# A change to a kernel

A Trainium2 kernel in raw Bass. Each change is traced through the code before it is run; then its result is given, and at the end why.

## The inputs

From the reference program:

~~~python
kernel_name = 'mk_seq_postln_d1_jaxref_r4_2e080e'
_drawn_inputs = setup_inputs
def setup_inputs(seed: int=0):
    np.random.seed(seed)
    _w = jnp.asarray
    def _L0_attn_setup():
        import jax, jax.numpy as jnp
        import numpy as np
        D_MODEL = 512
        N_HEADS = 16
        HEAD_DIM = D_MODEL // N_HEADS
        LN_EPS = 1e-06
        NEG_INF = float('-inf')
        def _layernorm_scale_only(x, scale):
            mean = jnp.mean(x, axis=-1, keepdims=True)
            var = jnp.var(x, axis=-1, keepdims=True)
            return (x - mean) * jax.lax.rsqrt(var + LN_EPS) * scale
        key = jax.random.key(seed)
        ks = jax.random.split(key, 4)
        B, S = (2, 512)
        x = jax.random.normal(ks[0], (B, S, D_MODEL), dtype=jnp.float32)
        Wqkv = jax.random.normal(ks[1], (D_MODEL, 3 * D_MODEL), dtype=jnp.float32) * 0.02
        q_ln_scale = jnp.ones((D_MODEL,), dtype=jnp.float32)
        k_ln_scale = jnp.ones((D_MODEL,), dtype=jnp.float32)
        out_W = jax.random.normal(ks[2], (D_MODEL, D_MODEL), dtype=jnp.float32) * 0.02
        return {'x': x, 'Wqkv': Wqkv, 'q_ln_scale': q_ln_scale, 'k_ln_scale': k_ln_scale, 'out_W': out_W}
    _L0_attn_in = _L0_attn_setup()
    def _L0_ffn_setup():
        import jax, jax.numpy as jnp
        import numpy as np
        ZERO_POINT = 128.0
        def _dequant(wq, scale):
            return (wq.astype(jnp.float32) - ZERO_POINT) * scale[:, None]
        key = jax.random.key(seed)
        ks = jax.random.split(key, 7)
        H, I = (512, 2048)
        B, S = (2, 512)
        hidden_state = jax.random.normal(ks[0], (B, S, H), dtype=jnp.float32)
        gate_w = jax.random.randint(ks[1], (I, H), 0, 64, dtype=jnp.int32)
        up_w = jax.random.randint(ks[2], (I, H), 0, 64, dtype=jnp.int32)
        down_w = jax.random.randint(ks[3], (H, I), 0, 64, dtype=jnp.int32)
        gate_scale = jax.random.uniform(ks[4], (I,), dtype=jnp.float32) * 0.02
        up_scale = jax.random.uniform(ks[5], (I,), dtype=jnp.float32) * 0.02
        down_scale = jax.random.uniform(ks[6], (H,), dtype=jnp.float32) * 0.02
        return {'hidden_state': hidden_state, 'gate_w': gate_w, 'gate_scale': gate_scale, 'up_w': up_w, 'up_scale': up_scale, 'down_w': down_w, 'down_scale': down_scale}
    _L0_ffn_in = _L0_ffn_setup()
    _d = {'L0_attn_x': _L0_attn_in['x'], 'L0_attn_Wqkv': _L0_attn_in['Wqkv'], 'L0_attn_q_ln_scale': _L0_attn_in['q_ln_scale'], 'L0_attn_k_ln_scale': _L0_attn_in['k_ln_scale'], 'L0_attn_out_W': _L0_attn_in['out_W'], 'L0_ffn_gate_w': _L0_ffn_in['gate_w'], 'L0_ffn_gate_scale': _L0_ffn_in['gate_scale'], 'L0_ffn_up_w': _L0_ffn_in['up_w'], 'L0_ffn_up_scale': _L0_ffn_in['up_scale'], 'L0_ffn_down_w': _L0_ffn_in['down_w'], 'L0_ffn_down_scale': _L0_ffn_in['down_scale']}
    _x0 = _d['L0_attn_x']
    _d['L0_attn_x'] = jax.random.normal(jax.random.fold_in(jax.random.key(seed), 1), (1, 4096, 512), dtype=_x0.dtype)
    del _x0
    return _d
def setup_inputs(seed=0):
    import zlib
    import numpy as np
    out = dict(_drawn_inputs(seed))
    spreads = {'L0_attn_q_ln_scale': (1.0, 0.6), 'L0_attn_k_ln_scale': (1.0, 0.6)}
    factors = {}
    for name, (base, spread) in spreads.items():
        noise = np.random.default_rng([zlib.crc32(name.encode()), seed]).standard_normal(out[name].shape)
        drawn = base * np.exp(spread * noise) if base else spread * noise
        out[name] = jnp.asarray(drawn.astype(out[name].dtype))
    for name, factor in factors.items():
        out[name] = (out[name] * factor).astype(out[name].dtype)
    return out
~~~

## The kernel

This version passes the check below. Parts that the changes do not touch are left out, as marked.

~~~python
from contextlib import ExitStack
import concourse.bass as bass
from concourse import mybir
F32 = mybir.dt.float32
F32R = mybir.dt.float32r
BF16 = mybir.dt.bfloat16
I32 = mybir.dt.int32
ALU = mybir.AluOpType
ACT = mybir.ActivationFunctionType
AX = mybir.AxisListType
P = 128
KIB = 1024
# ... lines 13 to 15 left out
HD = D // HEADS
INNER = 2048
CH = 512
NCH = S // CH
ST = CH // P
DC = D // P
HG = P // HD
NG = HEADS // HG
IC = INNER // P
KB = S // P
# ... lines 26 to 30 left out
ROWS = 3 * HD + 2
AHEAD = 3
def over_chunks(engine, body):
    body(0, -1, 0, False, True, 0)
    with engine.Fori(0, NCH // 2 - 1) as i:
        body(i * 2 + 1, i * 2, 1, True, True, i)
        body(i * 2 + 2, i * 2 + 1, 0, True, True, i + 1)
    body(NCH - 1, NCH - 2, 1, True, False, NCH // 2 - 1)
def key_load(sp, dr, keep, g, j, s):
    for r, src in enumerate(("k_hi", "k_lo", "k_hi")):
        sp.dma_start(keep["keys"][r * HD:(r + 1) * HD, j, :, :].bitcast(F32),
                     dr[src].rearrange("(g h r) s -> g r h s", h=HG, r=HD)[bass.ds(g, 1), :, :, j * CH:(j + 1) * CH]
                     .rearrange("g r h s -> (g r) h s")).then_inc(s, 16)
def one_load(sp, dr, keep, j, s):
    sp.dma_start(keep["keys"][3 * HD:ROWS, j, :, :].bitcast(F32), dr["one_rows"].rearrange("a (h s) -> a h s", h=HG)).then_inc(s, 16)
def query_load(sp, dr, keep, g, ch, b, s):
    for r, src in enumerate(("q_hi", "q_hi", "q_lo")):
        sp.dma_start(keep["queries"][r * HD:(r + 1) * HD, b, :, :].bitcast(F32),
                     dr[src].rearrange("(g h r) s -> g r h s", h=HG, r=HD)[bass.ds(g, 1), :, :, ch * CH:(ch + 1) * CH]
                     .rearrange("g r h s -> (g r) h s")).then_inc(s, 16)
    sp.dma_start(keep["queries"][3 * HD:ROWS, b, :, :].bitcast(F32),
                 dr["shift"].rearrange("a (g h) s -> a g h s", h=HG)[:, bass.ds(g, 1), :, ch * CH:(ch + 1) * CH]
                 .rearrange("a g h s -> a (g h) s")).then_inc(s, 16)
def value_load(sp, dr, to, g, j, s):
    sp.dma_start(to, dr["v"].rearrange("(b p) (g d) -> p b g d", p=P, d=P)[:, j * ST:(j + 1) * ST, bass.ds(g, 1), :]
                 .rearrange("p b g d -> p b (g d)")).then_inc(s, 16)
HALF = 2
# ... lines 58 to 60 left out
def ctx_load(sp, dr, keep, n, h):
    sp.dma_start(keep["cp_lo"][:, h, :, :].bitcast(F32),
                 dr["ctx"].rearrange("(g r) s -> r g s", r=P)[:, :, bass.ds(n * CH + h * HC, HC)]).then_inc(keep["ctx_in"][h], 16)
# ... lines 64 to 66 left out
def inv_load(sp, dr, keep, n):
    for h in range(HG):
        sp.dma_start(keep["y_raw"][h * HD:(h + 1) * HD, :, :],
                     dr["inverse"].rearrange("n (g h) s -> n h g s", h=HG)[bass.ds(n, 1), h, :, :]
                     .to_broadcast([HD, NG, CH])).then_inc(keep["inv_ready"], 16)
def weight_load(sp, dr, keep, to, j):
    sp.dma_start(to.bitcast(F32), dr["wq"].rearrange("(b t) p d -> b p t d", t=ST)[j]).then_inc(keep["weights_in"][j], 16)
def store_chunk(sp, dr, keep, g, ch):
    sp.wait_ge(keep["sums_taken"], NCH * g + ch + 2)
    sp.nop(nofuse=True)
# ... lines 77 to 79 left out
    sp.nop(nofuse=True)
    sp.dma_start(dr["ctx"].rearrange("(g r) s -> g r s", r=P)[bass.ds(g, 1), :, ch * CH:(ch + 1) * CH]
                 .rearrange("g r s -> (g r) s"), keep["ctx_out"][:, ch % 2, :]).then_inc(keep["ctx_stored"][ch % 2], 16)
def context(dve, keep, n, h):
# ... lines 84 to 86 left out
    if h == 0:
        dve.wait_ge(keep["inv_ready"], 16 * HG * n + 16 * HG)
# ... lines 89 to 94 left out
def project(nc, io, dr, keep):
    ACCS = 4
    SQUARES = 6
    WARM = 20
    NU, NJ = 3 * ST, 2 * DC
# ... lines 100 to 103 left out
    def plan(before, after):
        units = usual if after else final
        jobs = [[] for _ in units]
# ... lines 107 to 113 left out
    with ExitStack() as c:
        sb = lambda n, s, d=F32: c.enter_context(nc.sbuf_tensor(n, s, d))
        at = lambda n, s, offset, d=F32: nc.alloc_sbuf_tensor_at(n, s, d, offset=offset)
        sem = lambda n: c.enter_context(nc.semaphore(n))
# ... lines 118 to 149 left out
        fill_at = (nc.sbuf_base + 31) // 32 * 32
        zeros = sb("zeros", [P, 2 * HEADS * S // P // 4])
        one_fill = sb("one_fill", [2 * HG, CH])
        sb("squares_end", [P, (SQUARES * CH // 2 - 3 * CH // 2)])
        squares = at("squares", [P, SQUARES, CH], fill_at, BF16)
        whole = keep["whole"]
        turn = [c.enter_context(nc.psum_tensor(f"turn{i}", [P, 512], F32)) for i in range(2)]
        acc = [c.enter_context(nc.psum_tensor(f"acc{i}", [P, 512], F32)) for i in range(ACCS)]
        norms = [c.enter_context(nc.psum_tensor(f"norms_{n}", [P, 512], F32)) for n in "qk"]
        x_in = [sem(f"x_in{dc}") for dc in range(DC)]
        x_high = sem("x_high")
        x_low = sem("x_low")
        wqkv_in = [keep["weights_in"][3 * dc:3 * dc + 3] for dc in range(DC)]
        w_high_done = sem("w_high_done")
# ... lines 164 to 169 left out
        high_done = sem("high_done")
        low_done = sem("low_done")
        acc_full = sem("acc_full")
        v_taken = sem("v_taken")
# ... lines 174 to 177 left out
        qk_normed = sem("qk_normed")
# ... lines 179 to 181 left out
        parts_stored, zero_stored = keep["parts_stored"], keep["zero_stored"]
# ... lines 183 to 191 left out
        wq_stored = keep["wq_stored"]
# ... lines 193 to 197 left out
        def parts(own, i):
            return (x_hi[:, 0, i, :], x_lo[:, 0, i, :]) if spare(own, i) else (part_hi[:, i % 4, :], part_lo[:, i % 4, :])
# ... lines 200 to 204 left out
        def _(sp):
            def load_x(n, dc):
                sp.dma_start(x_raw[:, dc, :], xs[dc][:, bass.ds(n * CH, CH)]).then_inc(x_in[dc], 16)
# ... lines 208 to 217 left out
            sp.dma_start(dr["one_rows"].rearrange("a (h s) -> (a h) s", h=HG), one_fill[:]).then_inc(zero_stored, 16)
            sp.dma_start(ow_raw[:], io["out_w"].rearrange("(g r) e -> r g e", r=P)).then_inc(ow_in, 16)
            for s_, k in ((parts_stored, 32), (v_stored, 16), (wq_stored, 16)):
                for one in s_:
                    sp.sem_inc(one, k)
# ... lines 223 to 225 left out
            def store_float(n, e):
                sp.dma_start(dr["wq"][bass.ds(n * WT + e, 1)].rearrange("a p x -> (a p) x"), wq_f[:, e % 2, :])\
                  .then_inc(wq_stored[e % 2], 16)
            load_int(0, 0)
            load_int(0, 1)
            def body(n, c, par, before, after, half):
                for dc in range(DC if after else 0):
                    sp.wait_ge(x_low, DC * n + dc + 1)
                    sp.nop(nofuse=True)
                    load_x(n + 1, dc)
                for u, ((st, m), jobs) in enumerate(plan(before, after)):
                    if m == 2:
                        sp.wait_ge(v_taken, ST * n + st + 1)
                        sp.nop(nofuse=True)
                        sp.dma_start(dr["v"].rearrange("(t p) d -> t p d", p=P)[bass.ds(n * ST + st, 1)].rearrange("t p d -> (t p) d"),
                                     v_rows(after, st)).then_inc(v_stored[st % 2], 16)
                    for own, i in jobs:
                        o = n if own else c
                        sp.wait_ge(high_done, NJ * o + i + 1 + 2)
                        sp.nop(nofuse=True)
# ... lines 246 to 252 stand in the diff
                        e = u // 2
                        sp.wait_ge(floated, WT * n + e + 1)
                        sp.nop(nofuse=True)
                        store_float(n, e)
                        if after or e + 2 < WT:
                            load_int(n, e + 2)
                    if not after and u in (1, 3, 5):
                        ahead(u // 2)
            def ahead(j):
                if j == 0:
                    sp.wait_ge(w_low_done, 3 * DC)
                    sp.nop(nofuse=True)
                    sp.wait_ge(zero_stored, 80)
                    sp.nop(nofuse=True)
                    for one in parts_stored:
                        sp.wait_ge(one, 32 + 64 * AHEAD)
                        sp.nop(nofuse=True)
                    for one in v_stored:
                        sp.wait_ge(one, 16 + 32)
                        sp.nop(nofuse=True)
                    sp.wait_ge(fin_pool, 1 + NG)
                    sp.nop(nofuse=True)
                key_load(sp, dr, keep, 0, j, keep["k_in"][j])
                one_load(sp, dr, keep, j, keep["k_in"][j])
                if j == 0:
                    query_load(sp, dr, keep, 0, 0, 0, keep["q_in"][0])
                    value_load(sp, dr, keep["first_values"][:], 0, 0, keep["v_in"][0])
            over_chunks(sp, body)
        @block.gpsimd
        def _(pool):
            pool.memset(ident[:], 0.0).then_inc(fin_pool, 1)
            pool.wait_ge(fin_pool, 1)
            pool.affine_select(out=ident[:], in_=ident[:], compare_op=ALU.not_equal, fill=1.0, base=0,
                               pattern=[[-1, P]], channel_multiplier=1).then_inc(ident_ready, 1)
# ... lines 287 to 297 left out
            with pool.Fori(1, NCH) as n:
# ... lines 299 to 302 left out
        def _(pe):
            pe.sem_inc(high_done, 2)
            pe.sem_inc(low_done, 2)
            def wait_bank(n, c, units, u):
# ... lines 307 to 313 left out
                if m == 2:
                    pe.wait_ge(v_taken, ST * n + st + 1)
                else:
                    pe.wait_ge(qk_normed, 2 * ST * n + 2 * st + m + 1)
# ... lines 318 to 331 left out
            def job(o, par, i):
                pe.wait_ge(high_done, NJ * o + i + 1)
                pe.wait_ge(low_done, NJ * o + i + 1)
                pe.wait_ge(qk_normed, 2 * ST * o + 2 * ST)
# ... lines 336 to 339 left out
            def norm(o, i):
                pe.wait_ge(sq_ready, NJ * o + DC * i + DC)
                pe.wait_ge(norms_read, 2 * o + i + 1)
                for g in range(DC):
                    own = slice(g * HD, (g + 1) * HD)
                    ins = pe.matmul(norms[i][own, :], select[:], squares[:, (DC * i + g) % SQUARES, :], start=True, stop=True)
                ins.then_inc(norms_done, 1)
            def body(n, c, par, before, after, half):
                steps = plan(before, after)
                units = [x for x, _ in steps]
                due = []
                for u, (_, jobs) in enumerate(steps):
                    if before or u >= ACCS:
                        unit(n, c, par, units, u)
                    elif u == 0:
                        for dc in range(DC):
                            pe.wait_ge(x_low, dc + 1)
                            for a, (st, m) in enumerate(units[:ACCS]):
                                pe.wait_ge(w_low_done, 3 * dc + (m if st == 0 else 2) + 1)
                                ins = product(acc[a], par, st, m, dc)
                                if dc == DC - 1:
                                    ins.then_inc(acc_full, 1)
                    for own, i in jobs:
                        o = n if own else c
                        job(o, par if own else 1 - par, i)
                        if due:
                            norm(*due.pop(0))
                        if i % DC == DC - 1:
                            due.append((o, i // DC))
                    if not jobs and due:
                        norm(*due.pop(0))
                while due:
                    norm(*due.pop(0))
# ... lines 373 to 375 left out
            pe.wait_ge(dconst, 3)
            over_chunks(pe, body)
            pe.wait_ge(fin, 3)
# ... lines 379 to 384 stand in the diff
                act.wait_ge(x_in[dc], 16 * n + 16)
                act.activation(x_hi[:, par, dc, :], x_raw[:, dc, :], ACT.Copy).then_inc(x_high, 1)
            for dc in range(DC):
# ... lines 388 to 394 left out
            act.sem_inc(norms_done, 2)
            def square(own, o, i):
                act.wait_ge(turned, NJ * o + i + 1)
                b = turn[i % 2]
                if not spare(own, i):
                    act.wait_ge(parts_stored[i % 4], 64 * o + 32 * (i // 4) + (0 if own else 32))
# ... lines 401 to 403 left out
            def high(own, i):
                g = i % DC
                b = turn[i % 2]
                act.activation(parts(own, i)[0], b[:], ACT.Copy, scale=scales[:, i // DC, g:g + 1]).then_inc(high_done, 1)
            def take_v(n, u, st, after):
                act.wait_ge(acc_full, NU * n + u + 1)
                if after:
                    act.wait_ge(v_stored[st % 2], 32 * n + 16 * (st // 2) + 16)
                act.activation(v_rows(after, st), bank(n, u)[:], ACT.Copy).then_inc(v_taken, 1)
            def turn_float(n, e):
                b = e % 2
                act.wait_ge(int_in[b], 16 * (WT // 2) * n + 16 * (e // 2) + 16)
                act.wait_ge(wq_stored[b], 16 * (WT // 2) * n + 16 * (e // 2) + 16)
                act.wait_ge(whole_done, WT * n + e + 1)
                act.activation(wq_f[:, b, :], wq_int[:, b, :], ACT.Copy, bias=-ZERO_POINT).then_inc(floated, 1)
            def body(n, c, par, before, after, half):
                for u, ((st, m), jobs) in enumerate(plan(before, after)):
                    if not before and u == 4:
                        act.wait_ge(ow_in, 16)
                        act.activation(ow_hi[:], ow_raw[:], ACT.Copy).then_inc(ow_high, 1)
                    if m == 1 and after and st in x_parts:
                        if before and st == 0:
                            act.wait_ge(acc_full, NU * n)
                        for dc in x_parts[st]:
                            high_x(n + 1, 1 - par, dc)
                    if not after and u == NU - 1:
                        for own, i in jobs:
                            square(own, n, i)
# ... lines 432 to 437 stand in the diff
                    for own, i in jobs:
                        square(own, n if own else c, i)
                        high(own, i)
                    if u % 2 == 0:
                        turn_float(n, u // 2)
            over_chunks(act, body)
        @block.vector
        def _(dve):
# ... lines 446 to 475 left out
            dve.sem_inc(norms_read, 2)
            def low(own, o, i):
                g = i % DC
                hi, lo = parts(own, i)
                dve.wait_ge(high_done, NJ * o + i + 1 + 2)
                dve.scalar_tensor_tensor(lo, turn[i % 2][:], scales[:, i // DC, g:g + 1], hi.bitcast(F32), ALU.mult, ALU.subtract)\
                   .then_inc(low_done, 1)
            def measure(n, u, st, i):
                dve.wait_ge(acc_full, NU * n + u + 1)
# ... lines 485 to 491 left out
            def apply(n, par, u, st, i):
                dve.wait_ge(rstd_ready, 2 * ST * n + 2 * st + i + 1)
                dve.tensor_scalar(normed[:, par, i, st, :], bank(n, u)[:], mv[:, i, 0:1], rstd[:, i:i + 1],
                                  ALU.subtract, ALU.mult).then_inc(qk_normed, 1)
# ... lines 496 to 501 left out
            def body(n, c, par, before, after, half):
# ... lines 503 to 544 left out
def attend(nc, io, dr, keep, block):
# ... lines 546 to 548 left out
    RING = 3
# ... lines 550 to 556 left out
    NS = len(steps)
    first = [next(t for t in range(NS) if steps[t][0] == ch) for ch in range(NCH)]
    last = [x - 1 for x in first[1:] + [NS]]
    key_end = [max(t for t in range(NS) if steps[t][1] // ST == j) for j in range(NCH)]
    q_buffer = [0, 1, 2, 0, 1, 0, 1, 2]
    q_chunks = [[ch for ch in range(NCH) if q_buffer[ch] == b] for b in range(3)]
    Q_CREDIT = 2 * (NS - last[q_chunks[0][-1]])
    V_CREDIT = NS - first[NCH - 1]
# ... lines 565 to 590 left out
    with ExitStack() as c:
        sb = lambda n, s, d=F32: c.enter_context(nc.sbuf_tensor(n, s, d))
        sem = lambda n: c.enter_context(nc.semaphore(n))
        keys, queries = keep["keys"], keep["queries"]
        values = sb("values", [P, KB - ST, P])
        probs = sb("probs", [P, PB, HG, CH])
        total = sb("total", [P, 2, HG, CH])
        ones = sb("ones", [P, HD])
        ctx_out, sums_out = keep["ctx_out"], keep["sums_out"]
# ... lines 600 to 606 stand in the diff
        ones_ready = sem("ones_ready")
        scored = sem("scored")
        exped = sem("exped")
        masked = sem("masked")
        valued = sem("valued")
# ... lines 612 to 630 left out
        NU = len(units)
# ... lines 632 to 649 left out
        def stored(sp, chunks):
            for one in keep["parts_stored"]:
                sp.wait_ge(one, 64 * chunks)
            sp.wait_ge(keep["spare_stored"], 32 * DC)
            for one in keep["v_stored"]:
                sp.wait_ge(one, 16 + 32 * chunks)
        def sp_general(sp):
            stored(sp, NCH)
            for j in range(AHEAD):
                sp.wait_ge(k_in[j], 64)
            sp.wait_ge(q_in[0], 64)
            for j in range(AHEAD, NCH):
                one_load(sp, dr, keep, j, g_in)
            with sp.Fori(0, NG) as g:
                sp.wait_ge(g_split, g + 1)
                sp.nop(nofuse=True)
                for j in range(NCH):
                    key_load(sp, dr, keep, g, j, g_in)
                for ch in range(NCH):
                    done = [u for u, x in enumerate(units) if x[0] < ch]
                    if ch:
                        sp.wait_ge(g_scored, NU * g + len(done))
                        sp.nop(nofuse=True)
                    query_load(sp, dr, keep, g, ch, 0, g_in)
                sp.wait_ge(g_split, g + 2)
                sp.nop(nofuse=True)
                for a, part in ((0, g_hi), (1, g_lo)):
                    sp.dma_start(dr["shift"].rearrange("a (g h) (t q) -> a g (h t) q", h=HG, q=P)[a][bass.ds(g, 1)]
                                 .rearrange("g x q -> (g x) q"), part.bitcast(F32)).then_inc(g_out, 16)
                sp.wait_ge(g_out, 32 * g + 32)
                sp.nop(nofuse=True)
# ... lines 681 to 686 stand in the diff
                    if kind == "q":
                        mine = q_chunks[q_buffer[j]]
                        end = last[mine[mine.index(j) - 1]] + 1 - (NS if j == mine[0] else 0)
                        sp.wait_ge(scored, 2 * NS * g + 2 * end + Q_CREDIT)
# ... lines 691 to 713 stand in the diff
                    load("kv", 0)
                    load("q", 1)
                    for j in range(1, NCH):
                        load("kv", j)
                    store_chunk(sp, dr, keep, before, NCH - 1)
                for ch in range(2, NCH):
                    if before is not None or ch > 2:
                        load("q", ch)
                    store_chunk(sp, dr, keep, g, ch - 2)
                sp.wait_ge(ctx_stored[0], 32 * (NCH // 2) * g + 64)
                sp.nop(nofuse=True)
                sp.dma_start(flat[:], dr["sums"].rearrange("n (g h) (u s) -> n g h u s", h=HG, s=FLAT)[0, bass.ds(g, 1)]
                             .rearrange("g h u s -> (g h u) s")).then_inc(flat_in, 16)
                if g == NG - 1:
                    sp.wait_ge(scored, 2 * NS * g + 2 * (last[NCH - 2] + 1) + Q_CREDIT)
# ... lines 729 to 747 left out
            sp.wait_ge(scored, 2 * NS * (NG - 1) + 2 * (key_end[NCH - 1] + 1) + Q_CREDIT)
            sp.nop(nofuse=True)
            inv_load(sp, dr, keep, 0)
            for b in range(2):
                sp.wait_ge(keep["wq_stored"][b], 16 * (3 * IC // 2) + 16)
            for j in range(FRONT):
                sp.wait_ge(scored, 2 * NS * (NG - 1) + 2 * (key_end[j] + 1) + Q_CREDIT)
                sp.nop(nofuse=True)
                weight_load(sp, dr, keep, keep["w_front"][:, j * ST:(j + 1) * ST, :], j)
        def pool_attention(pool, general):
# ... lines 758 to 772 left out
            for g in range(NG):
                for t in range(NS):
                    if diagonal(t):
                        pool.wait_ge(exped, 2 * NS * g + 2 * t + 2 + RING)
                        view = probs[:, t % PB, :, cut(t):cut(t) + P]
                        pool.nop(nofuse=True)
                        pool.affine_select(out=view, in_=view, compare_op=ALU.is_ge, fill=0.0, base=0,
                                           pattern=[[0, HG], [1, P]], channel_multiplier=-1).then_inc(masked, 1)
        def pe_attention(pe, general):
            if general:
                pe.sem_inc(g_read, 2)
                with pe.Fori(0, NG) as g:
                    for u, (ch, h, qt, kc) in enumerate(units):
                        if (h, qt, kc) == (0, 0, 0):
                            pe.wait_ge(g_in, 16 * (NCH - AHEAD) + 16 * ((3 + 1) * NCH + 3 * NCH) * g + 16 * (3 * NCH + 4 * (ch + 1)))
                        pe.wait_ge(g_read, NU * g + u + 1)
                        pe.matmul(score[u % 2][:, 0, :], queries[0:ROWS, 0, h, qt * P:(qt + 1) * P],
                                  keys[0:ROWS, kc, h, :], start=True, stop=True).then_inc(g_scored, 1)
                    pe.wait_ge(g_ident, 2)
                    pe.wait_ge(g_top, len(edges) * (g + 1))
# ... lines 793 to 799 stand in the diff
                t, p = divmod(u, 2)
                ch, kb = steps[t]
                if p == 0 and t in first:
                    mine = q_chunks[q_buffer[ch]]
                    pe.wait_ge(q_in[q_buffer[ch]], 64 * len(mine) * g + 64 * (mine.index(ch) + 1))
                if p == 0 and kb == ST * ch:
                    pe.wait_ge(k_in[ch], 48 * g + 64)
                pe.wait_ge(exped, 2 * NS * g + u + 1)
                for i in range(2):
                    h = 2 * p + i
                    ins = pe.matmul(score[u % RING][:, i, cut(t):], keys[0:ROWS, kb // ST, h, kb % ST * P:(kb % ST + 1) * P],
                                    queries[0:ROWS, q_buffer[ch], h, cut(t):], start=True, stop=True)
                ins.then_inc(scored, 1)
            def weigh(g, t):
                ch, kb = steps[t]
                pe.wait_ge(exped, 2 * NS * g + 2 * t + 2 + RING)
                if diagonal(t):
                    pe.wait_ge(masked, NM * g + masks_before(t) + 1)
                if kb == ST * ch:
                    pe.wait_ge(v_in[ch], 16 * g + 16)
# ... lines 820 to 832 left out
                ins.then_inc(valued, 1)
            def group(g, before, after):
                done = early
                for t in range(NS):
                    for u in range(done, scored_before[t]):
                        if u < 2 * NS:
                            scores(g, u)
                        elif after:
                            scores(g + 1, u - 2 * NS)
                    done = scored_before[t]
                    weigh(g, t)
                    if t - TOTAL_LAG in last:
                        sum_total(pe, g, last.index(t - TOTAL_LAG))
# ... lines 846 to 852 stand in the diff
                group(g, g - 1 if g else None, g < NG - 1)
        def act_attention(act, general):
            if general:
                with act.Fori(0, NG) as g:
                    for e, u in enumerate(edges):
                        act.wait_ge(g_scored, NU * g + u + 1)
                        if e >= 2:
                            act.wait_ge(g_top, len(edges) * g + e - 1)
                        act.activation(g_copy[:, e % 2, :], score[u % 2][:, 0, :], ACT.Copy).then_inc(g_copied, 1)
            act.sem_inc(exped, RING)
            def take_ctx(g, ch):
                act.wait_ge(valued, NS * g + last[ch] + 1 + V_CREDIT)
                act.wait_ge(ctx_stored[ch % 2], 32 * (NCH // 2) * g + 32 * (ch // 2) + 32)
                act.activation(ctx_out[:, ch % 2, :], ctx[:], ACT.Copy).then_inc(ctx_taken, 1)
            def group(g, before):
                for t in range(NS):
                    act.wait_ge(valued, NS * g + t - PB + 1 + V_CREDIT)
                    act.wait_ge(added, NA * g + adds_before(t - PB + 1) + A_CREDIT)
                    for p in range(2):
                        u = 2 * t + p
                        act.wait_ge(scored, 2 * NS * g + u + 1 + Q_CREDIT)
# ... lines 874 to 883 left out
        def dve_attention(dve, general):
            dve.memset(ones[:], 1.0).then_inc(ones_ready, 1)
            dve.sem_inc(g_split, 1)
            if general:
                with dve.Fori(0, NG) as g:
                    for u, (ch, h, qt, kc) in enumerate(units):
                        if kc == 0 and u:
                            dve.wait_ge(g_top, len(edges) * g + sum(x < u for x in edges))
                        if kc < ch:
                            dve.wait_ge(g_scored, NU * g + u + 1)
                            dve.tensor_reduce(g_part[:, kc:kc + 1], score[u % 2][:, 0, :], AX.X, ALU.max).then_inc(g_read, 1)
                        else:
# ... lines 896 to 898 left out
                            dve.wait_ge(g_read, NU * g + u + 1 + 2)
# ... lines 900 to 902 left out
                    dve.tensor_scalar(g_full, score[2][:, 0, 0:P], -1.0, None, ALU.mult).then_inc(g_ident, 1)
# ... lines 904 to 907 left out
            dve.sem_inc(added, A_CREDIT)
            dve.sem_inc(ctx_taken, 1)
            dve.sem_inc(sums_taken, 1)
            dve.sem_inc(inverse_stored, 16)
            for b in range(2):
                dve.sem_inc(ctx_stored[b], 32)
# ... lines 914 to 917 left out
            for g in range(NG):
                for t in range(NS):
                    ch, kb = steps[t]
                    if not by_pe(t) and (place(t) or not ch):
                        dve.wait_ge(exped, 2 * NS * g + 2 * t + 2 + RING)
# ... lines 923 to 938 left out
                        dve.reciprocal(flat_inv[:], flat[:]).then_inc(inverted, 1)
                    if t - TOTAL_LAG - 1 in last:
                        take_sums(g, last.index(t - TOTAL_LAG - 1))
# ... lines 942 to 948 stand in the diff
                                            ("t", 0), ("ic", 14), ("t", 1), ("ic", 15)]
    short = [x for x in full if x[0] == "ic"]
    NJ, NHEAD = len(full), HALF
    FREE = 2
    with ExitStack() as c:
        sb = lambda n, s, d=F32: c.enter_context(nc.sbuf_tensor(n, s, d))
        sem = lambda n: c.enter_context(nc.semaphore(n))
        at = lambda n, s, offset, d=F32: nc.alloc_sbuf_tensor_at(n, s, d, offset=offset)
        w_front = keep["w_front"]
        w_back = sb("w_back", [P, 3 * IC - FRONT * ST, D], F32R)
        ow_hi, ow_lo = keep["ow_hi"], keep["ow_lo"]
        xt_hi = sb("xt_hi", [P, 2, DC, CH], F32R)
        xt_lo = sb("xt_lo", [P, 2, DC, CH], F32R)
# ... lines 962 to 1009 left out
        measured = [sem(f"measured{k}") for k in range(2)]
        averaged = [sem(f"averaged{k}") for k in range(2)]
# ... lines 1012 to 1018 stand in the diff
        def t_end(n):
            return NHEAD if isinstance(n, int) and n == 0 else start(n - 1) + full.index(("t", 1)) + 1
# ... lines 1021 to 1027 left out
        FLAT = CH * HEADS // P
# ... lines 1029 to 1031 left out
        def sp_forward(sp):
# ... lines 1033 to 1045 left out
            def body(n, c, par, before, after, pairs):
                if after:
                    for h in range(2):
                        sp.wait_ge(half_used, HALF * (n + 1) + h + 1)
                        ctx_load(sp, dr, keep, n + 1, h)
                        x_load(sp, io, keep, n + 1, h)
                    if before:
                        sp.wait_ge(summed[1], ST * n)
                    else:
                        sp.wait_ge(inv_stored, 16)
                        sp.wait_ge(c_ready, HALF)
                    sp.nop(nofuse=True)
                    inv_load(sp, dr, keep, n + 1)
                if before:
                    for st in range(ST):
                        store(n - 1, 1 - par, st)
# ... lines 1062 to 1064 left out
        def pool_forward(pool):
# ... lines 1066 to 1074 left out
            def body(n, c, par, before, after, pairs):
                if before:
                    for st in range(ST):
                        root(1, n - 1, st)
                if after:
                    for st in range(ST):
                        root(0, n + 1, st)
# ... lines 1082 to 1097 left out
        def pe_forward(pe):
# ... lines 1099 to 1113 left out
            def head():
# ... lines 1115 to 1117 left out
                def turn(st):
# ... lines 1119 to 1124 left out
                pe.sem_inc(slot_free, FREE)
# ... lines 1126 to 1143 left out
            def program(v):
# ... lines 1145 to 1171 left out
                def down(n, i, first_chunk):
                    pe.wait_ge(h_ready, IC * n + i + 1 + 2)
# ... lines 1174 to 1180 left out
                def body(n, c, par, before, after, pairs):
                    for pos, (kind, i) in enumerate(full if after else short):
                        j = start(n) + pos
                        if kind == "o":
                            project_out(j, pos, n + 1, i)
                        elif kind == "t":
                            transpose(j, pos, n + 1, 1 - par, i)
                        else:
                            gate_up(j, pos, n, par, i, not before)
                            if i:
                                down(n, i - 1, not before)
                            elif before:
                                down(n - 1, IC - 1, False)
# ... lines 1194 to 1196 left out
                pe.wait_ge(h_ready, IC * (NCH - 1) + i + 1 + 2)
# ... lines 1198 to 1205 left out
        def act_forward(act):
# ... lines 1207 to 1218 left out
            def take_y(n):
                act.wait_ge(downed, IC * (n + 1))
# ... lines 1221 to 1223 left out
            def body(n, c, par, before, after, pairs):
                for pos, (kind, i) in enumerate(full if after else short):
                    j = start(n) + pos
                    if before and pos == 1:
                        take_y(n - 1)
                    if kind == "t":
                        high(j, pos, n + 1, 1 - par, i)
                    elif kind == "ic":
                        act.wait_ge(slot_full, j + 1)
                        act.wait_ge(h_ready, IC * n + i + 1)
                        act.activation(hidden[:, i % 2, :], slot[pos % 2][0][:], ACT.Silu,
                                       scale=gate_scale[:, i:i + 1]).then_inc(gated, 1)
# ... lines 1236 to 1247 left out
        def dve_forward(dve):
# ... lines 1249 to 1263 left out
            def residual(j, pos, n, par, h, stored):
                dve.wait_ge(slot_full, j + 1)
                if h == 0:
                    dve.wait_ge(out_stored[par], stored)
# ... lines 1268 to 1272 left out
                dve.sem_inc(slot_free, 1)
                dve.sem_inc(half_used, 1)
# ... lines 1275 to 1301 left out
            def body(n, c, par, before, after, pairs):
                waiting = []
                for pos, (kind, i) in enumerate(full if after else short):
                    j = start(n) + pos
                    if kind == "o":
                        if not before and i == 0:
                            dve.wait_ge(inv_stored, 16)
                        residual(j, pos, n + 1, 1 - par, i, 16 * ST * (pairs + par + 1))
                        waiting += [(0, n + 1, 1 - par, i * HALF + q) for q in range(HALF)]
                    elif kind == "t":
                        low(j, pos, n + 1, 1 - par, i)
                    else:
                        make_hidden(j, pos, n, i)
                        for w in waiting:
                            norm_end(*w)
                        waiting = []
                        if before and 1 <= i <= ST:
                            add_y(n - 1, 1 - par, i - 1)
                            waiting = [(1, n - 1, 1 - par, i - 1)]
                        if after and i in (7, 9):
                            context(dve, keep, n + 1, i // 9)
# ... lines 1323 to 1328 left out
            def head_scale(st):
                h, rows = st // HALF, slice(st % HALF * P, (st % HALF + 1) * P)
                dve.wait_ge(keep["ctx_in"][h], 16)
                dve.wait_ge(keep["inv_ready"], 16 * HG)
# ... lines 1333 to 1346 left out
            dve.sem_inc(half_used, 2)
            dve.sem_inc(h_ready, 2)
            for b in range(2):
                dve.sem_inc(out_stored[b], 16 * ST)
            dve.sem_inc(keep["c_scaled"], HALF)
            dve.sem_inc(keep["c_high"], HALF)
# ... lines 1353 to 1359 left out
            dve.sem_inc(half_used, 1)
# ... lines 1361 to 1366 left out
            dve.sem_inc(half_used, 1)
# ... lines 1368 to 1373 left out
            over_chunks(dve, body)
# ... lines 1375 to 1382 left out
                norm_begin(1, NCH - 1, 1, st, LN_EPS)
                dve.tensor_scalar(less[:, st:st + 1], mv[:, 1, st, 0:1], -1.0, None, ALU.mult).then_inc(negated, 1)
        @block.sync
# ... lines 1386 to 1394 stand in the diff
                sp.wait_ge(out_stored[b], 16 * ST * (NCH // 2 + 1))
        @block.gpsimd
        def _(pool):
            plain = pool.value_load(plain_flag, min_val=0, max_val=1)
            with pool.If(plain):
                pool_attention(pool, False)
                pool_forward(pool)
            with pool.Else():
                pool_attention(pool, True)
                pool_forward(pool)
        @block.tensor
        def _(pe):
            plain = pe.value_load(plain_flag, min_val=0, max_val=1)
# ... lines 1408 to 1434 left out
def build(nc, io):
    def scratch(name, shape, dt):
        return nc.dram_tensor(name, shape, dt, kind="Internal").ap()
    dr = {
        "q_hi": scratch("q_hi", (D, S), F32), "q_lo": scratch("q_lo", (D, S), F32),
        "k_hi": scratch("k_hi", (D, S), F32), "k_lo": scratch("k_lo", (D, S), F32),
        "v": scratch("v_rows", (S, D), F32),
        "shift": scratch("shift", (2, HEADS, S), F32), "one_rows": scratch("one_rows", (2, HG * CH), F32),
        "ctx": scratch("ctx", (D, S), F32),
# ... lines 1444 to 1447 left out
    with ExitStack() as c:
        sb = lambda n, s, d: c.enter_context(nc.sbuf_tensor(n, s, d))
        sem = lambda n: c.enter_context(nc.semaphore(n))
        keep = {
            "flags": sb("flags", [P, 2], I32), "ow_hi": sb("ow_hi", [P, NG, D], F32R), "ow_lo": sb("ow_lo", [P, NG, D], F32R),
            "whole": sb("whole", [P, D], F32),
            "parts_stored": [sem(f"parts_stored{i}") for i in range(4)], "spare_stored": sem("spare_stored"), "v_stored": [sem(f"v_stored{i}") for i in range(2)],
            "k_in": [sem(f"k_in{j}") for j in range(NCH)], "v_in": [sem(f"v_in{j}") for j in range(NCH)],
            "q_in": [sem(f"q_in{b}") for b in range(3)],
            "wq_stored": [sem(f"wq_stored{b}") for b in range(2)],
# ... lines 1458 to 1465 left out
        with ExitStack() as both:
            keep["keys"] = both.enter_context(nc.sbuf_tensor("keys", [P, NCH, HG, CH], F32R))
            keep["queries"] = both.enter_context(nc.sbuf_tensor("queries", [P, 3, HG, CH], F32R))
            keep["first_values"] = both.enter_context(nc.sbuf_tensor("first_values", [P, ST, P], F32))
            keep["cp_hi"] = both.enter_context(nc.sbuf_tensor("cp_hi", [P, HALF, NG, HC], F32R))
            at = lambda n, s, offset, d=F32: nc.alloc_sbuf_tensor_at(n, s, d, offset=offset)
            keys_at, queries_at = base, base + 64 * KIB
            keep.update(keys_at=keys_at, queries_at=queries_at, values_at=queries_at + 24 * KIB, cp_hi_at=queries_at + 26 * KIB)
            keep["w_front"] = at("w_front", [P, FRONT * ST, D], keys_at, F32R)
            keep["y_raw"] = at("y_raw", [P, ST, D], keys_at + 56 * KIB)
            keep["cp_lo"] = at("cp_lo", [P, HALF, NG, HC], queries_at, F32R)
            keep["x_res"] = at("x_res", [P, HALF, HALF, D], queries_at + 8 * KIB)
            project(nc, io, dr, keep)
            late_at = (nc.sbuf_base + 31) // 32 * 32
            with ExitStack() as last:
                keep["ctx_out"] = last.enter_context(nc.sbuf_tensor("ctx_out", [P, 2, CH], F32))
                keep["sums_out"] = last.enter_context(nc.sbuf_tensor("sums_out", [P, 2, CH], F32))
                keep["x1_late"] = at("x1_late", [P, ST, D], late_at)
                with nc.Block() as block:
                    last_total, programs = attend(nc, io, dr, keep, block)
                    finish(nc, io, dr, keep, block, last_total, programs)
def kernel(**inputs):
    import numpy as np
    import concourse.bacc as bacc
    from concourse.bass_utils import run_bass_kernel_spmd
    x, wqkv, q_scale, k_scale, out_w, gate_w, gate_scale, up_w, up_scale, down_w, down_scale = (
        np.asarray(inputs[n]) for n in NAMES)
    x = x.reshape(S, D)
    gate, up = (w.reshape(IC, P, DC, P).transpose(0, 3, 2, 1).reshape(IC, 1, P, D) for w in (gate_w, up_w))
    down = down_w.T.reshape(IC, 1, P, D)
    laid = {
        "x": x, "x_t": x.T, "wqkv": wqkv, "out_w": out_w, "down_scale": down_scale,
        "q_scale": q_scale.reshape(DC, P).T, "k_scale": k_scale.reshape(DC, P).T,
        "gate_scale": gate_scale.reshape(IC, P).T, "up_scale": up_scale.reshape(IC, P).T,
        "wq": np.concatenate([gate, up, down], axis=1).reshape(3 * IC, P, D),
# ... lines 1501 to 1511 left out
~~~

## The check

Each version is built for the chip and then run in the instruction-level simulator with its race detector on. The run must end, and the outputs must be finite and agree with the reference within bounds. A version can fail by a data race, a semaphore race, a deadlock, NaN or inf, wrong values, a read of memory that it has not written, or a refusal by the build. The simulator fills memory that was never written with NaN and refuses most reads of bytes that still belong to an earlier tile.

## Change 1, to the kernel above

~~~diff
--- before.py
+++ after.py
@@ -246,7 +246,8 @@
                         sp.wait_ge(low_done, NJ * o + i + 1 + 2)
                         sp.nop(nofuse=True)
                         g = i % DC
-                        for part, to in zip(parts(own, i), (("q_hi", "k_hi"), ("q_lo", "k_lo"))):
+                        by_act = not after and u == NU - 1
+                        for part, to in list(zip(parts(own, i), (("q_hi", "k_hi"), ("q_lo", "k_lo"))))[1 if by_act else 0:]:
                             sp.dma_start(dr[to[i // DC]][g * P:(g + 1) * P, bass.ds(o * CH, CH)], part.bitcast(F32))\
                                .then_inc(spare_stored if spare(own, i) else parts_stored[i % 4], 16)
                     if u % 2 == 0:
@@ -379,6 +380,12 @@
             for k in range(2):
                 ins = pe.transpose(norms[0][0:1, k * P:(k + 1) * P], check[:, k:k + 1], ident[:])
             ins.then_inc(check_turned, 1)
+            pe.wait_ge(v_taken, ST * NCH)
+            pe.wait_ge(qk_normed, 2 * ST * NCH)
+            pe.wait_ge(keep["k_in"][0], 64)
+            pe.wait_ge(keep["q_in"][0], 64)
+            for h in range(HG):
+                pe.matmul(acc[h][:], keep["keys"][0:ROWS, 0, h, 0:P], keep["queries"][0:ROWS, 0, h, :], start=True, stop=True)
         @block.scalar
         def _(act):
             def high_x(n, par, dc):
@@ -432,6 +439,11 @@
                         take_v(n, u, st, after)
                         for own, i in jobs:
                             high(own, i)
+                        for own, i in jobs:
+                            g = i % DC
+                            act.wait_ge(high_done, NJ * n + i + 1 + 2)
+                            act.dma_start(dr["k_hi"][g * P:(g + 1) * P, n * CH:(n + 1) * CH], parts(own, i)[0].bitcast(F32))\
+                               .then_inc(parts_stored[i % 4], 16)
                         continue
                     if m == 2:
                         take_v(n, u, st, after)
@@ -600,7 +612,8 @@
         FLAT = HG * CH // P
         flat = sb("flat", [P, FLAT])
         flat_inv = sb("flat_inv", [P, FLAT])
-        score = [c.enter_context(nc.psum_tensor(f"score{i}", [P, 2, CH], F32)) for i in range(RING)]
+        score = [c.enter_context(nc.psum_tensor(f"score{i}", [P, 2, CH], F32)) for i in (2, 0, 1)]
+        score = score[1:] + score[:1]
         ctx = c.enter_context(nc.psum_tensor("ctx_acc", [P, CH], F32))
         sums = c.enter_context(nc.psum_tensor("sums_acc", [P, CH], F32))
         k_in, v_in, q_in = keep["k_in"], keep["v_in"], keep["q_in"]
@@ -681,6 +694,12 @@
             for j in range(AHEAD):
                 key_load(sp, dr, keep, 0, j, g_again)
             query_load(sp, dr, keep, 0, 0, 0, g_again)
+        def value_rows(j):
+            return values[:, (j - 1) * ST:j * ST, :] if j else keep["first_values"][:]
+        def sp_first(sp):
+            for j in range(1, AHEAD):
+                query_load(sp, dr, keep, 0, j, q_buffer[j], q_in[q_buffer[j]])
+                value_load(sp, dr, value_rows(j), 0, j, v_in[j])
         def sp_attention(sp):
             def group(g, before):
                 def load(kind, j):
@@ -691,23 +710,18 @@
                         sp.nop(nofuse=True)
                         query_load(sp, dr, keep, g, j, q_buffer[j], q_in[q_buffer[j]])
                         return
-                    if before is not None or j >= AHEAD:
-                        end = key_end[j] + 1 - NS
-                        sp.wait_ge(scored, 2 * NS * g + 2 * end + Q_CREDIT)
-                        sp.nop(nofuse=True)
-                        key_load(sp, dr, keep, g, j, k_in[j])
-                        if before is None:
-                            one_load(sp, dr, keep, j, k_in[j])
-                        sp.wait_ge(valued, NS * g + end + V_CREDIT)
-                        sp.nop(nofuse=True)
-                    to = values[:, (j - 1) * ST:j * ST, :] if j else keep["first_values"][:]
-                    value_load(sp, dr, to, g, j, v_in[j])
+                    end = key_end[j] + 1 - NS
+                    sp.wait_ge(scored, 2 * NS * g + 2 * end + Q_CREDIT)
+                    sp.nop(nofuse=True)
+                    key_load(sp, dr, keep, g, j, k_in[j])
+                    if before is None:
+                        one_load(sp, dr, keep, j, k_in[j])
+                    sp.wait_ge(valued, NS * g + end + V_CREDIT)
+                    sp.nop(nofuse=True)
+                    value_load(sp, dr, value_rows(j), g, j, v_in[j])
                 if before is None:
                     stored(sp, NCH)
-                    load("q", 1)
-                    load("kv", 1)
-                    load("q", 2)
-                    for j in range(2, NCH):
+                    for j in range(AHEAD, NCH):
                         load("kv", j)
                 else:
                     load("q", 0)
@@ -793,7 +807,7 @@
                     pe.transpose(score[2][:, 0, 0:P], g_max, g_idt).then_inc(g_turned, 1)
                     pe.wait_ge(g_split, g + 2)
                 pe.wait_ge(g_again, 16 * (3 * AHEAD + 4))
-            pe.sem_inc(scored, Q_CREDIT)
+            pe.sem_inc(scored, Q_CREDIT + (0 if general else 2))
             pe.sem_inc(valued, V_CREDIT)
             pe.sem_inc(totaled, 2)
             def scores(g, u):
@@ -846,7 +860,7 @@
                     elif before is not None and t == TOTAL_LAG - 1:
                         sum_total(pe, before, NCH - 1)
             early = scored_before[NS - 1] - 2 * NS
-            for u in range(early):
+            for u in range(0 if general else 2, early):
                 scores(0, u)
             pe.wait_ge(ones_ready, 1)
             for g in range(NG):
@@ -942,7 +956,7 @@
                     elif g and t == TOTAL_LAG:
                         take_sums(g - 1, NCH - 1)
         keep["totaled"], keep["sums_bank"] = totaled, sums
-        programs = (sp_general, sp_attention, pool_attention, pe_attention, act_attention, dve_attention)
+        programs = (sp_first, sp_general, sp_attention, pool_attention, pe_attention, act_attention, dve_attention)
         return lambda pe: sum_total(pe, NG - 1, NCH - 1), programs
 def finish(nc, io, dr, keep, block, last_total, programs):
     full = [("ic", i) for i in range(9)] + [("o", 0), ("ic", 9), ("ic", 10), ("o", 1), ("ic", 11), ("ic", 12), ("ic", 13),
@@ -1012,7 +1026,7 @@
         var_ready = [sem(f"var_ready3{k}") for k in range(2)]
         rooted = [sem(f"rooted{k}") for k in range(2)]
         normed = [sem(f"normed{k}") for k in range(2)]
-        sp_general, sp_attention, pool_attention, pe_attention, act_attention, dve_attention = programs
+        sp_first, sp_general, sp_attention, pool_attention, pe_attention, act_attention, dve_attention = programs
         plain_flag, narrow_flag = keep["flags"][0:1, 0:1], keep["flags"][0:1, 1:2]
         def start(n):
             return NHEAD + NJ * n
@@ -1386,9 +1400,10 @@
         def _(sp):
             plain = sp.value_load(plain_flag, min_val=0, max_val=1)
             with sp.If(plain):
-                sp.nop()
+                sp_first(sp)
             with sp.Else():
                 sp_general(sp)
+                sp_first(sp)
             sp_attention(sp)
             sp_forward(sp)
             for b in range(2):
~~~

### Trace

1. The hunks, in order.
- SP's store loop in `project`: in the last unit of the last chunk the hi part is skipped and only lo is stored.
- PE end of `project`: four matmuls from `keys` chunk 0 and `queries` buffer 0 into `acc[0..3]`, behind `v_taken`, `qk_normed`, `k_in[0]` and `q_in[0]`.
- ACT: the skipped hi stores, to `k_hi`, incrementing `parts_stored[i % 4]`.
- `attend`: PSUM allocation order 2, 0, 1, then the list is rotated.
- SP: `sp_first` loads `queries` 1, 2 and `values` 1, 2 without waits; `load` and the first-group branch are simplified.
- PE: `scored` gets 2 more in the plain case, and the early loop starts at 2.
- The `programs` tuple gains `sp_first`; SP calls it in both branches.

2. Moved store. NU = 12 and NJ = 8, so the unit is u = 11. Are its jobs all k jobs, as the literal `k_hi` requires? ACT runs `square` for every job of that unit before any `high`, and only two `turn` banks exist. The unit can hold at most two jobs, and in index order the final ones are i = 6, 7. Then g = 2, 3, the same rows SP would write. SP's slice `[1:]` leaves `("q_lo", "k_lo")` with index 1, hence `k_lo`. `n` is the Python integer 7 in that body, so columns 3584:4096 match. ACT can issue a plain DMA, and bitcasting to F32 keeps source and target dtypes equal.

3. Does the hi part exist when ACT issues it? `high_done` starts at 2 from PE. The activation for (7, i) brings it to 56 + i + 3, exactly the value waited for. That waits for the producer's completion rather than trusting queue order.

4. Semaphore totals. The body of `spare` is left out, but `32 * DC` = 128 means four spare jobs, and parts addressed as `x_hi[:, 0, i, :]` need i < 4. For `parts_stored[2]`: 32 credit + 15 jobs x 32 = 512 = 64 x 8. Before the last job `square` waits for 64*7 + 32 + 0 = 480, which is everything earlier. The last 32 now comes as 16 from SP and 16 from ACT. The only later printed wait is 512 in `stored`, the full total, so no partial count can stand in for one of the two DMAs.

5. PE's new waits. Total `v_taken` is 4*8 = 32, and `qk_normed` is 2*4*8 = 64. Both are reached without anything PE has yet to issue, since its chunk work is done. `k_in[0]` is three key loads plus `one_load` = 64; `q_in[0]` is four loads = 64. SP issues them in `ahead(0)` at u = 1 of the last chunk, behind stores and flags that do not depend on these matmuls. No cycle appears. The two acc waits cover the last readers: `take_v` and `apply`, which follows `measure` through `rstd_ready`.

6. Banks. `project` allocates turn 0, 1; acc 2-5; norms 6, 7. `attend` formerly put score0 on 0, 1. Now the first tensor, named score2, takes 0, 1; score0 takes 2, 3; score1 takes 4, 5. Rotation yields [score0, score1, score2]. So `score[0][:, 0/1]` is acc0/acc1 and `score[1][:, 0/1]` is acc2/acc3. In `scores`, u = 0 uses h = 0, 1 and u = 1 uses h = 2, 3. At t = 0 the stationary slice is `keys[.., 0, h, 0:P]`, and the moving slice starts at `cut(0)`, which for the first diagonal block is 0. Operands and destinations agree. Each output is 512 fp32, one bank, with `start=True`.

7. Who orders those matmuls before ACT reads? ACT waits for `scored` >= 122 + u + 1. Here NS = 144, last[5] = 83 and Q_CREDIT = 2*61 = 122. The plain credit is 124, which admits u = 0 and u = 1. But `pe.sem_inc` is not attached to the matmuls, and the Trainium skill, in its PSUM page, says a sequencer-side increment can fire while a matmul is in flight. Completion must therefore come from the boundary between the `project` and `attend` blocks. The printed code already leans on that boundary: `dve.memset(ones[:], 1.0)` writes reused SBUF with no wait. The boundary code itself is not printed, so this point remains a risk rather than a demonstrated race.

8. Counting after the skip. `exped` starts at RING = 3, so u = 2 passes at 3 and uses score[2], banks 0 and 1. u = 3 needs exped = 4, after ACT has read score[0]. u = 2 raises `scored` to 125, the value ACT expects. The skipped waits on `k_in[0]` and `q_in[0]` were made by PE in `project`. `early` comes from an unseen list; the skip needs it to be at least 2. In the general case both changes revert: no added credit, and the loop starts at 0. General units then overwrite the acc banks from the same PE queue.

9. `sp_first`, DRAM side. It now precedes `stored`. Are query chunks 1 and 2 in DRAM? `ahead(0)` waited for 32 + 64*3 = 224 on every `parts_stored`, exactly chunks 0-2, because each slot is reused only after its former store has finished. `shift` and `one_rows` are behind `zero_stored` 80.

10. Value rows of chunks 1 and 2: `ahead(0)` asks only 16 + 32 on `v_stored`, which is chunk 0. Is the rest unordered? In chunk 6 `take_v` at st = 2, 3 waits for 32*6 + 16 + 16 = 224, which is every earlier store of that parity, chunks 0-5 among them. Its `v_taken` increment is awaited by SP before the chunk 6 store. The chain store, ACT, `v_taken`, SP closes the read of rows 512:1536.

11. `sp_first`, SBUF side. What went: `stored` ahead of these writes, and the `scored` waits of `load("q", 1)` and `load("q", 2)`. Those were credit waits: buffer 1 needed 2*(112 - 144) + 122 = 58. Engine readers of the old bytes end at the block boundary. Store DMAs may still be in flight from `part_hi`, `part_lo`, the last `v_rows`, `x_hi`/`x_lo` parity 0 and `wq_f`. The targets are `queries` buffers 1, 2 and the first 4 KiB of `values`, 8 KiB past `late_at` after `ctx_out` and `sums_out`. The addresses of those sources are left out, so overlap can be neither shown nor excluded.

12. General branch. `sp_first` follows `sp_general`, whose last turn waits for `g_split` g + 2 and `g_out`. DVE's and PE's scratch use and the `shift` rewrite are finished. `g_again` reloads only keys 0-2 and query buffer 0, disjoint from the new targets.

13. `load` rewritten. With `before` None it is called for j = 3..7, all formerly in the same branch; for later groups the condition was always true. Each chunk is loaded once: q_in[1], q_in[2] reach 64 and v_in[1], v_in[2] reach 16. Tuple packing and unpacking both have seven names in the same order.

14. Weighing: no printed line yields a fault. The riskiest accesses are the `values`/`queries` writes before `stored`, whose layout is unseen, and the hand-over of acc banks to `score`, closed by the block boundary plus the `v_taken`/`qk_normed` waits. If it fails, a data race between a `sp_first` load and a pending store would be met first. The forecast is a pass.

Verdict before the run: it passes the check (chance of passing: 71 in 100).

### Result

The version read memory that it had not written, or went out of bounds.

~~~text
RuntimeError: Attempt to read data for psum tensor score0 (id: 10) accessed memory that's potentially conflicting with
  - acc0 (line 157, 
~~~

## Trying a fix

The message, cut after `line 157, `, refuses a read of PSUM tensor `score0` (id 10) because its bytes may conflict with `acc0`; 157 is given for `acc0`. The added matmuls at the end of `project` write `acc[h][:]`. `attend` allocates `score0` over banks 2 and 3, and the PE loop starts at `2`, so nothing writes u = 0 and u = 1 through a score tensor. ACT then reads `score0`, whose bytes belong to `acc0`; `score1` has the same slip with acc2 and acc3. Equal addresses do not make equal tensors. A repair must have one tensor written and read. Rotating names or adding waits cannot do that, and matmuls moved back would undo the change. The pair therefore has to live across `project` and `attend`, with `acc` as its views, and be released before `finish`.

~~~diff
--- before.py
+++ after.py
@@ -155,5 +155,5 @@
         whole = keep["whole"]
         turn = [c.enter_context(nc.psum_tensor(f"turn{i}", [P, 512], F32)) for i in range(2)]
-        acc = [c.enter_context(nc.psum_tensor(f"acc{i}", [P, 512], F32)) for i in range(ACCS)]
+        acc = [keep["score_pair"][i // 2][:, i % 2, :] for i in range(ACCS)]
         norms = [c.enter_context(nc.psum_tensor(f"norms_{n}", [P, 512], F32)) for n in "qk"]
         x_in = [sem(f"x_in{dc}") for dc in range(DC)]
@@ -613,6 +613,5 @@
         flat = sb("flat", [P, FLAT])
         flat_inv = sb("flat_inv", [P, FLAT])
-        score = [c.enter_context(nc.psum_tensor(f"score{i}", [P, 2, CH], F32)) for i in (2, 0, 1)]
-        score = score[1:] + score[:1]
+        score = keep["score_pair"] + [c.enter_context(nc.psum_tensor("score2", [P, 2, CH], F32))]
         ctx = c.enter_context(nc.psum_tensor("ctx_acc", [P, CH], F32))
         sums = c.enter_context(nc.psum_tensor("sums_acc", [P, CH], F32))
@@ -1491,4 +1490,6 @@
             keep["cp_lo"] = at("cp_lo", [P, HALF, NG, HC], queries_at, F32R)
             keep["x_res"] = at("x_res", [P, HALF, HALF, D], queries_at + 8 * KIB)
+            banks = ExitStack()
+            keep["score_pair"] = [banks.enter_context(nc.psum_tensor(f"score{i}", [P, 2, CH], F32)) for i in range(2)]
             project(nc, io, dr, keep)
             late_at = (nc.sbuf_base + 31) // 32 * 32
@@ -1499,4 +1500,5 @@
                 with nc.Block() as block:
                     last_total, programs = attend(nc, io, dr, keep, block)
+                    banks.close()
                     finish(nc, io, dr, keep, block, last_total, programs)
 def kernel(**inputs):
~~~

All four early products now reach ACT through the tensors that PE wrote. Both phases still total eight banks: 4 + 2 + 2 in `project`, 4 + 2 + 1 + 1 in `attend`; closing `banks` before `finish` returns the pair. The main risks are left-out uses of `acc` that need a handle rather than a view, and a race at the block boundary or in the unwaited `sp_first` loads, hidden until now. These leave a pass likely, not certain. Chance of passing: 77 in 100.

The patched version failed with a data race.

~~~text
RaceCondition: Single-core race (core 0)
WRITE(queries) without proper synchronization with prior op READ(wq_f_59) that updates wq_stored0 to 400, but this WRITE only waited on wq_stored0 >= 384. Both are SDMA packets (numbered per (queue, engine) ring, over the whole run, in the order their producers registered them): prior is packets on HWDGE queue of SP (qSPDynamicHW) engines 0,1,2,3,4,5,6,7,8,9,10,11,12,13,14,15 (#308 on engine 0); current is packets on HWDGE queue of SP (qSPDynamicHW) engines 0,1,2,3,4,5,6,7,8,9,10,11,12,13,14,15 (#323 on engine 0): the two DMAs spray these bytes over their engines differently (or the simulator  [cut]
[cut]
~~~

### A second try, on top of the first

The first fault is gone; another that it hid now shows, which step 11 left open. The message, cut after `or the simulator`, says WRITE(queries), packet #323 on engine 0, waited only for `wq_stored0` >= 384, while the prior READ(wq_f_59), #308, takes it to 400. The count is 16 credit plus 24 stores of 16; the last store from buffer 0 is e = 4 of chunk 7. `sp_first` has no wait before its writes to `queries` 1 and 2. One queue does not order them where the two DMAs spray differently. The added call of `sp_first`, ahead of `stored`, set it off: `stored` awaited part stores issued after that read. The repair can await 400 on both `wq_stored`. Other store sources likely lie there too, one now read from ACT's queue, so `stored` belongs first as well.

~~~diff
--- before.py
+++ after.py
@@ -697,4 +697,8 @@
             return values[:, (j - 1) * ST:j * ST, :] if j else keep["first_values"][:]
         def sp_first(sp):
+            stored(sp, NCH)
+            for one in keep["wq_stored"]:
+                sp.wait_ge(one, 16 * (3 * IC // 2) + 16)
+            sp.nop(nofuse=True)
             for j in range(1, AHEAD):
                 query_load(sp, dr, keep, 0, j, q_buffer[j], q_in[q_buffer[j]])
~~~

The waits 400, 512, 128 and 272 are full totals of stores issued in `project`, so every store source is read before `sp_first` writes, on SP's queue and on ACT's. None depends on attention work, so no cycle arises, and the repeated `stored` in `sp_attention` stays harmless. The early scores, the moved hi stores and the dropped `scored` waits remain. A race still hidden at the hand-over of `score0` or in left-out lines is the main risk. Chance of passing: 80 in 100.

The patched version passed the check.

The runs confirm that `score_pair` ends the refusal and that the waits end the race; a chip was not run. `score_pair` only gives both phases one tensor: PE still writes the early scores and ACT still reads them, so for that fault it quiets the check. The `wq_stored` waits at 400 name exactly the count that the message found missing. `stored` rests on a guess at left-out addresses; neither kind of wait was tested alone, and the two together may order more than needed. In the plain case it gives up the issue of `sp_first`'s loads before `stored`. The second try speaks of "one now read from ACT's queue": by step 2 there may be two, the hi parts of i = 6 and 7, but `plan` is left out.

## Why change 1 failed

The first rule is the simulator's, stated with the check: bytes in PSUM belong to the tensor that wrote them, and most reads of them by another tensor are refused. Before the change, PE wrote units 0 and 1 through `score[u % RING]` before ACT read them.

For this fault only the checker objects: the rotated order places score0 over acc0 and acc1, so ACT would read the same bytes that PE wrote. A chip is not run.

The second fault is an ordering one. Within one ring a later packet's write comes after an earlier packet's read, but nothing is ordered across engines. Before the change `stored` stood ahead of the loads into `queries` 1 and 2. It waits for the part stores of u = 11, which follow the `wq_f` stores of u = 8 and u = 10 on SP's queue, so on a shared ring their completion implies those reads. `sp_first` went in without that wait or one on `wq_stored`.

The trace in hindsight. Step 6 stopped too early, though its banks and operands are right. It concluded "Operands and destinations agree" from addresses, and assumed that two allocations over the same banks hand data on. Asking which instruction writes `score0` under that name before ACT's unit 0 would have shown none in the plain case.

Step 7 asked only when the matmuls complete, not who owns the result. Step 14 called the hand-over "closed by the block boundary plus the `v_taken`/`qk_normed` waits"; those order accesses and transfer no ownership. Its "no printed line yields a fault" was false, since the allocation, the skipped units and the credit are all printed. Its forecast of a pass was wrong, and the fault met first was not the data race.

That race was real, though. Step 11 named both `wq_f` and the `queries` buffers, and rightly said that the addresses are left out. What it could have counted is that `sp_first` waits for no `wq_stored` at all. The separate `sem_inc` on `scored` of step 7 is unchanged in the patched version, which passed.

To carry over. When a change computes a result in one phase and reads it in the next through a second PSUM tensor over the same banks, check that the read has an earlier write under its own tensor name; matching banks and correct ordering do not satisfy this simulator. When it also moves loads ahead of a wait, count which pending stores that wait covered, the indirect ones included.
